# A change to a kernel

A Trainium2 kernel in raw Bass. Each change is traced through the code before it is run; then its result is given, and at the end why.

## The inputs

The reference program's inputs, by name, type and shape:

~~~text
dense_ctx: float32 [512, 16]
ids: int32 [512, 32]
tbl_0: float32 [125000, 16]
tbl_1: float32 [12500, 16]
tbl_2: float32 [125000, 16]
tbl_3: float32 [125000, 16]
tbl_4: float32 [125000, 16]
tbl_5: float32 [1250, 16]
tbl_6: float32 [1250, 16]
tbl_7: float32 [1250, 16]
tbl_8: float32 [1000, 16]
tbl_9: float32 [1000, 16]
tbl_10: float32 [1000, 16]
tbl_11: float32 [12500, 16]
tbl_12: float32 [1250, 16]
tbl_13: float32 [125000, 16]
tbl_14: float32 [1250, 16]
tbl_15: float32 [125000, 16]
tbl_16: float32 [1250, 16]
tbl_17: float32 [125000, 16]
tbl_18: float32 [125000, 16]
tbl_19: float32 [1000, 16]
tbl_20: float32 [1000, 16]
tbl_21: float32 [1250, 16]
tbl_22: float32 [12500, 16]
tbl_23: float32 [1000, 16]
tbl_24: float32 [12500, 16]
tbl_25: float32 [12500, 16]
tbl_26: float32 [1250, 16]
tbl_27: float32 [125000, 16]
tbl_28: float32 [12500, 16]
tbl_29: float32 [1000, 16]
tbl_30: float32 [12500, 16]
tbl_31: float32 [1250, 16]
W_top1: float32 [208, 512]
b_top1: float32 [512]
W_top2: float32 [512, 256]
b_top2: float32 [256]
W_top3: float32 [256, 1]
L0_rec_W0: float32 [32, 32, 64]
L0_rec_W1: float32 [32, 64, 64]
L0_rec_W2: float32 [32, 64, 64]
~~~

## The kernel

This version passes the check below.

~~~python
from contextlib import ExitStack
import numpy as np
import concourse.bass as bass
from concourse import mybir
F32 = mybir.dt.float32
I32 = mybir.dt.int32
ALU = mybir.AluOpType
ACT = mybir.ActivationFunctionType
P = 128
M = 32
D = 16
K = 64
TILE = 512
PAIR = 2 * TILE
BS = PAIR // D
NC = M * K // P
GC = 2
NG = NC // GC
LC = 4
NL = NC // LC
RING = 5
L2_ORDER = [*range(NG - LC // GC, NG), *range(NG - LC // GC)]
P2_POOL = (2, 3, 8, 9, 11)
P2_DVE = ((0, 2), (4, 2), (6, 2), (10, 1))
P2_TURN = {c: n + 3 for n, (first, count) in enumerate(P2_DVE) for c in range(first, first + count)}
P2_DVE_OPS = 2 + len(P2_DVE)
N0 = 4
G0 = N0 // GC
HALF = M // 2
FG = P // HALF
FC = PAIR // FG
ROWS = M + HALF
SLOT = ROWS * PAIR
FJ = M // 2
H1 = 512
H2 = 256
FIRST_SHIFT = 12
def slot_shift(i):
    return (FIRST_SHIFT + i) % NC
def build(nc, fold, row_base, dense_t, ids, table, w0_fwd, w0_bwd, w1, w2, w_top1, b_top1, w_top2, b_top2, w_top3, eye, y):
    NP = ids.shape[1]
    NB = NP // 2
    ND = dense_t.shape[0]
    C1 = H1 // P
    C2 = H2 // P
    NZ = 3
    x0_dram = nc.dram_tensor("x0_scratch", (NP, ROWS, PAIR), F32, kind="Internal").ap()
    with ExitStack() as ctx:
        def sb(name, shape, dt=F32):
            return ctx.enter_context(nc.sbuf_tensor(name, shape, dt))
        def psum(name, shape):
            return ctx.enter_context(nc.psum_tensor(name, shape, F32))
        def sem(name):
            return ctx.enter_context(nc.semaphore(name))
        ids_sb = sb("ids_sb", [P, NP, FJ], I32)
        base_sb = sb("base_sb", [P, FJ], I32)
        rows_sb = sb("rows_sb", [P, NP, FJ], I32)
        gath = [sb(f"gath{q}", [P, FJ * D]) for q in range(2)]
        ident = sb("ident", [P, P])
        x0_t = sb("x0_t", [P, 2 * P])
        x0rep = sb("x0rep", [P, PAIR])
        x0far = sb("x0far", [P, 2, FC])
        x0sh_own = [sb(f"x0sh_own{q}", [P, NC - LC, PAIR]) for q in range(2)]
        x0sh_shared = sb("x0sh_shared", [P, LC, PAIR])
        x2_sb = sb("x2_sb", [P, PAIR])
        ring = sb("ring", [P, RING, GC, PAIR])
        w0_sb = sb("w0_sb", [P, N0 + FG, K])
        w1_sb = sb("w1_sb", [P, NC, K])
        w2_sb = sb("w2_sb", [P, NC, K])
        wt1_sb = sb("wt1_sb", [P, 2, H1])
        fold_sb = sb("fold_sb", [P, K])
        wt2_sb = sb("wt2_sb", [P, C1, H2])
        wt3_sb = sb("wt3_sb", [P, C2])
        bt1_sb = sb("bt1_sb", [P, C1])
        bt2_sb = sb("bt2_sb", [P, C2])
        relu_z = [sb(f"relu_z{l}", [P, TILE]) for l in range(NZ)]
        z = [[sb(f"z{l}_{n}", [P, P]) for n in range(2)] for l in range(NZ)]
        mlp_in_01 = sb("mlp_in_01", [2 * K, P])
        mlp_in_2d = sb("mlp_in_2d", [K + ND, NB, P])
        h1 = sb("h1", [P, C1, P])
        h2 = sb("h2", [P, C2, P])
        y_sb = sb("y_sb", [P, NB])
        w0_bwd_sb = x2_sb[:, 0:(N0 + FG) * K].rearrange("p (c k) -> p c k", k=K)
        acc = [psum(f"acc{n}", [P, TILE]) for n in range(2)]
        x1_ps = psum("x1_ps", [P, PAIR])
        x2_ps = psum("x2_ps", [P, PAIR])
        aux = psum("aux", [P, PAIR])
        x0_ps = aux[:, TILE + 2 * P:PAIR]
        y_ps = aux[:, TILE:TILE + 1]
        ids_in = sem("ids_in")
        base_in = sem("base_in")
        ident_in = sem("ident_in")
        w0_in = sem("w0_in")
        w0b_in = sem("w0b_in")
        w1_in = sem("w1_in")
        w2_in = sem("w2_in")
        mlp_in = sem("mlp_in")
        rows_ready = sem("rows_ready")
        w0_sym = sem("w0_sym")
        gathered = [sem(f"gathered{q}") for q in range(2)]
        transposed = sem("transposed")
        x0_copied = sem("x0_copied")
        x0_stored = [sem(f"x0_stored{q}") for q in range(2)]
        rep_in = sem("rep_in")
        rep_copied = sem("rep_copied")
        far_in = sem("far_in")
        own_in = [[sem(f"own_in{q}_{g}") for g in range(NL - 1)] for q in range(2)]
        first_in = sem("first_in")
        shared_in = sem("shared_in")
        ring_ready = sem("ring_ready")
        ring_used = sem("ring_used")
        far_dve = sem("far_dve")
        far_pool = sem("far_pool")
        far_used = sem("far_used")
        p2_dve = sem("p2_dve")
        p2_pool = sem("p2_pool")
        p2_used = sem("p2_used")
        x1_ready = sem("x1_ready")
        x1_b_ready = sem("x1_b_ready")
        x2_ready = sem("x2_ready")
        x2_sb_ready = sem("x2_sb_ready")
        acc_read = sem("acc_read")
        z_step = sem("z_step")
        z_last = sem("z_last")
        z_added = [sem(f"z_added{l}") for l in range(NZ)]
        z_folded = sem("z_folded")
        mlp_in_ready = sem("mlp_in_ready")
        h1_mm = sem("h1_mm")
        h1_ready = sem("h1_ready")
        h2_mm = sem("h2_mm")
        h2_ready = sem("h2_ready")
        y_mm = sem("y_mm")
        y_ready = sem("y_ready")
        y_out = sem("y_out")
        def x0_chunks(q, c, n):
            if c < NC - LC:
                return x0sh_own[q][:, c:c + n, :]
            return x0sh_shared[:, c - (NC - LC):c - (NC - LC) + n, :]
        PER_PAIR = NG + G0
        def layer1_turn(p, g):
            return G0 + PER_PAIR * p + g
        def layer0_turn(p, n):
            return PER_PAIR * p + n
        def unit(p, layer):
            if p == 0 and layer == 0:
                return 0
            if p == NP - 1 and layer == 2:
                return 3 * p + 2
            return 3 * p + (-1, 1, 3)[layer]
        def bank(p, layer):
            return acc[unit(p, layer) % 2]
        block = ctx.enter_context(nc.Block())
        @block.sync
        def _(sp):
            def wait_stored(p):
                sp.wait_ge(x0_stored[p % 2], 32 * (p // 2 + 1))
            def load_rep(p):
                if p >= 1:
                    sp.wait_ge(rep_copied, p)
                src = bass.AP(x0_dram.tensor, p * SLOT, [[PAIR, M], [4 * PAIR, 4], [1, PAIR]])
                sp.dma_start(x0rep[:], src).then_inc(rep_in, 16)
            def load_far(p):
                if p >= 1:
                    sp.wait_ge(far_used, p)
                src = bass.AP(x0_dram.tensor, p * SLOT, [[FC, P], [HALF * PAIR, 2], [1, FC]])
                sp.dma_start(x0far[:], src).then_inc(far_in, 16)
            def load_shifts(p, c, n, then):
                src = bass.AP(x0_dram.tensor, p * SLOT + slot_shift(c) * PAIR, [[PAIR, M], [0, 4], [1, n * PAIR]])
                sp.dma_start(x0_chunks(p % 2, c, n), src).then_inc(then, 16)
            def load_own(p, g):
                if p >= 2:
                    sp.wait_ge(p2_used, NL * (p - 2) + g + 2)
                load_shifts(p, LC * g, LC, own_in[p % 2][g])
            def load_shared(p):
                if p >= 1:
                    sp.wait_ge(p2_used, NL * (p - 1) + 1)
                load_shifts(p, LC * (NL - 1), LC, shared_in)
            sp.dma_start(ids_sb[:], ids).then_inc(ids_in, 16)
            sp.dma_start(base_sb[:], row_base).then_inc(base_in, 16)
            sp.dma_start(ident[:], eye).then_inc(ident_in, 16)
            sp.dma_start(w0_sb[:], w0_fwd).then_inc(w0_in, 16)
            sp.dma_start(w0_bwd_sb, w0_bwd).then_inc(w0b_in, 16)
            sp.dma_start(w1_sb[:], w1).then_inc(w1_in, 16)
            sp.dma_start(w2_sb[:], w2).then_inc(w2_in, 16)
            sp.dma_start(wt1_sb[:, 0, :], w_top1[0:2 * K, :]).then_inc(mlp_in, 16)
            sp.dma_start(wt1_sb[0:K + ND, 1, :], w_top1[2 * K:NZ * K + ND, :]).then_inc(mlp_in, 16)
            sp.dma_start(fold_sb[:], fold).then_inc(mlp_in, 16)
            sp.dma_start(wt2_sb[:], w_top2.rearrange("(c p) n -> p c n", p=P)).then_inc(mlp_in, 16)
            sp.dma_start(wt3_sb[:], w_top3).then_inc(mlp_in, 16)
            sp.dma_start(bt1_sb[:], b_top1).then_inc(mlp_in, 16)
            sp.dma_start(bt2_sb[:], b_top2).then_inc(mlp_in, 16)
            sp.dma_start(mlp_in_2d[K:K + ND, :, :], dense_t.rearrange("n (i b) -> n i b", b=P)).then_inc(mlp_in, 16)
            wait_stored(0)
            load_rep(0)
            load_shifts(0, 0, GC, first_in)
            load_shifts(0, GC, GC, own_in[0][0])
            load_far(0)
            for g in range(1, NL - 1):
                load_own(0, g)
            load_shared(0)
            wait_stored(1)
            load_rep(1)
            load_far(1)
            load_own(1, 0)
            for g in range(1, NL - 1):
                load_own(1, g)
            for p in range(NP - 1):
                load_shared(p + 1)
                if p + 2 < NP:
                    wait_stored(p + 2)
                    load_rep(p + 2)
                    load_far(p + 2)
                    for g in range(NL - 1):
                        load_own(p + 2, g)
        @block.gpsimd
        def _(pool):
            ahead = [(p, jj) for p in range(NP) for jj in range(FJ)]
            steps = [0]
            def gather(n):
                for p, jj in ahead[:n]:
                    if p >= 2 and jj == 0:
                        pool.wait_ge(transposed, p - 1)
                    pool.indirect_dma_start(
                        out=gath[p % 2][:, D * jj:D * jj + D], out_offset=None, in_=table,
                        in_offset=bass.IndirectOffsetOnAxis(ap=rows_sb[:, p, jj:jj + 1], axis=0),
                    ).then_inc(gathered[p % 2], 16)
                del ahead[:n]
            def add(out, a, b, then):
                nc.gpsimd.tensor_tensor(out, a, b, ALU.add).then_inc(then, 1)
            def sum_z(p, l):
                r = relu_z[l]
                pool.wait_ge(acc_read, unit(p, l) + 1)
                for n in (256, 128):
                    add(r[:, 0:n], r[:, 0:n], r[:, n:2 * n], z_step)
                    steps[0] += 1
                    pool.wait_ge(z_step, steps[0])
                i, q = divmod(p, 2)
                if i >= 2 and q == 0:
                    pool.wait_ge(z_folded, 2 * (i - 1))
                add(z[l][i % 2][:, BS * q:BS * q + BS], r[:, 0:BS], r[:, BS:2 * BS], z_added[l])
            def far_products(p):
                pool.wait_ge(far_in, 16 * (p + 1))
                nc.gpsimd.tensor_tensor(x0far[:, 0, :], x0far[:, 0, :], x0far[:, 1, :], ALU.mult).then_inc(far_pool, 1)
            def layer2(p):
                pool.wait_ge(x2_sb_ready, p + 1)
                for c in P2_POOL:
                    chunk = x0_chunks(p % 2, c, 1)[:, 0, :]
                    nc.gpsimd.tensor_tensor(chunk, chunk, x2_sb[:], ALU.mult).then_inc(p2_pool, 1)
            pool.wait_ge(rows_ready, 1)
            gather(FJ)
            pool.wait_ge(transposed, 1)
            gather(4)
            pool.wait_ge(x0_stored[0], 32)
            gather(4)
            pool.wait_ge(rep_in, 16)
            gather(8)
            for p in range(NP):
                more = 4 if p == 0 else 3
                pool.wait_ge(ring_ready, layer1_turn(p, 0) + 1)
                if p == 0:
                    sum_z(0, 0)
                gather(more)
                pool.wait_ge(ring_ready, layer1_turn(p, 2) + 1)
                if p >= 1:
                    sum_z(p - 1, 2)
                gather(more)
                pool.wait_ge(ring_ready, layer1_turn(p, 4) + 1)
                gather(more)
                pool.wait_ge(ring_ready, layer1_turn(p, 6) + 1)
                gather(more)
                if p + 1 < NP:
                    far_products(p + 1)
                layer2(p)
                sum_z(p, 1)
                if p + 1 < NP:
                    sum_z(p + 1, 0)
                gather(4)
        @block.scalar
        def _(act):
            def spread_tile(src, x, t):
                for half in range(2):
                    last = nc.scalar.activation(x[64 * half:64 * half + 64, TILE * t:TILE * t + TILE],
                                                src[64 * t:64 * t + 64, :], ACT.Relu)
                return last
            def spread(src, x, ready):
                spread_tile(src, x, 0)
                spread_tile(src, x, 1).then_inc(ready, 1)
            def keep_z(src, l):
                nc.scalar.activation(relu_z[l][:], src[:], ACT.Relu).then_inc(acc_read, 1)
            def layer0_done(p):
                act.wait_ge(ring_used, layer0_turn(p, G0 - 1) + 1)
                act.wait_ge(far_used, p + 1)
                if p:
                    act.wait_ge(ring_ready, layer1_turn(p - 1, NG - 1) + 1)
                if p:
                    spread(bank(p, 0), x1_ps, x1_ready)
                    act.wait_ge(z_added[0], p)
                else:
                    spread_tile(bank(0, 0), x1_ps, 0).then_inc(x1_ready, 1)
                    act.wait_ge(x1_b_ready, 1)
                keep_z(bank(p, 0), 0)
            def layer1_done(p):
                act.wait_ge(ring_used, layer1_turn(p, NG - 1) + 1)
                if p:
                    act.wait_ge(p2_dve, P2_DVE_OPS * p)
                for t in range(2):
                    spread_tile(bank(p, 1), x2_ps, t).then_inc(x2_ready, 1)
                if p:
                    act.wait_ge(p2_pool, len(P2_POOL) * p)
                spread(bank(p, 1), x2_sb, x2_sb_ready)
                if p:
                    act.wait_ge(z_added[1], p)
                keep_z(bank(p, 1), 1)
            def layer2_done(p):
                act.wait_ge(p2_used, NL * (p + 1))
                if p:
                    act.wait_ge(z_added[2], p)
                keep_z(bank(p, 2), 2)
            def copy_x0(p):
                act.wait_ge(transposed, p + 1)
                if p:
                    act.wait_ge(x0_stored[(p - 1) % 2], 32 * ((p - 1) // 2 + 1))
                nc.scalar.activation(x0_t[:], x0_ps, ACT.Copy).then_inc(x0_copied, 1)
                act.wait_ge(x0_copied, p + 1)
                q, base = p % 2, p * SLOT
                whole = bass.AP(x0_dram.tensor, base, [[BS, P], [8 * PAIR, 4], [1, BS]])
                act.dma_start(whole, x0_t[:].rearrange("p (g b) -> p g b", b=BS)).then_inc(x0_stored[q], 16)
                wrap = bass.AP(x0_dram.tensor, base + M * PAIR, [[BS, P], [8 * PAIR, 2], [1, BS]])
                act.dma_start(wrap, x0_t[:, 0:P].rearrange("p (g b) -> p g b", b=BS)).then_inc(x0_stored[q], 16)
            def copy_rep(p):
                act.wait_ge(rep_in, 16 * (p + 1))
                for t in range(2):
                    last = nc.scalar.activation(aux[:, TILE * t:TILE * t + TILE], x0rep[:, TILE * t:TILE * t + TILE], ACT.Copy)
                last.then_inc(rep_copied, 1)
            def copy_z01(i):
                act.wait_ge(z_folded, 2 * i + 1)
                if i:
                    act.wait_ge(h1_mm, i)
                nc.scalar.activation(mlp_in_01[:], aux[:, 0:P], ACT.Copy).then_inc(mlp_in_ready, 1)
            def copy_z2(i):
                act.wait_ge(z_folded, 2 * i + 2)
                nc.scalar.activation(mlp_in_2d[0:K, i, :], aux[0:K, P:2 * P], ACT.Copy).then_inc(mlp_in_ready, 1)
            def finish_h1(i):
                act.wait_ge(h1_mm, i + 1)
                if i:
                    act.wait_ge(h2_mm, i)
                for c in range(C1):
                    nc.scalar.activation(h1[:, c, :], aux[:, P * c:P * c + P], ACT.Relu,
                                         bias=bt1_sb[:, c:c + 1]).then_inc(h1_ready, 1)
            def finish_h2(i):
                act.wait_ge(h2_mm, i + 1)
                if i:
                    act.wait_ge(y_mm, i)
                for c in range(C2):
                    last = nc.scalar.activation(h2[:, c, :], aux[:, TILE + P * c:TILE + P * c + P], ACT.Relu,
                                                bias=bt2_sb[:, c:c + 1])
                last.then_inc(h2_ready, 1)
            def finish_y(i):
                act.wait_ge(y_mm, i + 1)
                nc.scalar.activation(y_sb[:, i:i + 1], y_ps, ACT.Copy).then_inc(y_ready, 1)
                act.wait_ge(y_ready, i + 1)
                act.dma_start(y[i * P:i * P + P, :], y_sb[:, i:i + 1]).then_inc(y_out, 16)
            copy_x0(0)
            copy_rep(0)
            layer0_done(0)
            act.wait_ge(mlp_in, 8 * 16)
            for p in range(NP):
                i, q = divmod(p, 2)
                if p == 0:
                    copy_x0(1)
                if q == 0 and i:
                    copy_z01(i - 1)
                    copy_z2(i - 1)
                    act.wait_ge(mlp_in_ready, 2 * i)
                    if i >= 2:
                        act.wait_ge(y_ready, i - 1)
                if q == 1 and i:
                    finish_h2(i - 1)
                    act.wait_ge(h2_ready, i)
                    act.wait_ge(h1_ready, C1 * i)
                if p + 1 < NP:
                    act.wait_ge(x0_copied, p + 2)
                    copy_rep(p + 1)
                layer1_done(p)
                if p + 1 < NP:
                    layer0_done(p + 1)
                if p + 2 < NP:
                    copy_x0(p + 2)
                if q == 0 and i:
                    finish_h1(i - 1)
                if q == 1 and i:
                    finish_y(i - 1)
                layer2_done(p)
            copy_z01(NB - 1)
            copy_z2(NB - 1)
            finish_h1(NB - 1)
            finish_h2(NB - 1)
            finish_y(NB - 1)
            act.wait_ge(y_out, 16 * NB)
        @block.vector
        def _(dve):
            x1_bc = x1_ps[:].unsqueeze(1).broadcast_to([P, GC, PAIR])
            x2_bc = [x2_ps[:].unsqueeze(1).broadcast_to([P, n, PAIR]) for n in (1, 2)]
            def free_turn(turn):
                if turn >= RING:
                    dve.wait_ge(ring_used, turn + 1 - RING)
            def layer0(p):
                q = p % 2
                dve.wait_ge(rep_copied, p + 1)
                for n in range(G0):
                    if p == 0 and n == 0:
                        dve.wait_ge(first_in, 16)
                    else:
                        dve.wait_ge(own_in[q][0], 16 * (p // 2 + 1))
                    turn = layer0_turn(p, n)
                    free_turn(turn)
                    nc.vector.tensor_tensor(ring[:, turn % RING, :, :], x0_chunks(q, GC * n, GC),
                                            aux[:].unsqueeze(1).broadcast_to([P, GC, PAIR]),
                                            ALU.mult).then_inc(ring_ready, 1)
            def layer1(p):
                q = p % 2
                dve.wait_ge(x1_ready, p + 1)
                for g in range(NG):
                    if g * GC // LC == NL - 1:
                        dve.wait_ge(shared_in, 16 * (p + 1))
                    else:
                        dve.wait_ge(own_in[q][g * GC // LC], 16 * (p // 2 + 1))
                    turn = layer1_turn(p, g)
                    free_turn(turn)
                    nc.vector.tensor_tensor(ring[:, turn % RING, :, :], x0_chunks(q, GC * g, GC), x1_bc,
                                            ALU.mult).then_inc(ring_ready, 1)
            def layer2(p):
                for t in range(2):
                    dve.wait_ge(x2_ready, 2 * p + t + 1)
                    half = x0sh_shared[:, :, TILE * t:TILE * t + TILE]
                    x2_half = x2_ps[:, TILE * t:TILE * t + TILE].unsqueeze(1).broadcast_to([P, LC, TILE])
                    nc.vector.tensor_tensor(half, half, x2_half, ALU.mult).then_inc(p2_dve, 1)
                for c, n in P2_DVE:
                    chunk = x0_chunks(p % 2, c, n)
                    nc.vector.tensor_tensor(chunk, chunk, x2_bc[n - 1], ALU.mult).then_inc(p2_dve, 1)
            dve.wait_ge(ids_in, 16)
            dve.wait_ge(base_in, 16)
            nc.vector.tensor_tensor(rows_sb[:], ids_sb[:], base_sb[:].unsqueeze(1).broadcast_to([P, NP, FJ]),
                                    ALU.add).then_inc(rows_ready, 1)
            dve.wait_ge(w0_in, 16)
            dve.wait_ge(w0b_in, 16)
            nc.vector.tensor_tensor(w0_sb[:], w0_sb[:], w0_bwd_sb, ALU.add).then_inc(w0_sym, 1)
            layer0(0)
            dve.wait_ge(far_in, 16)
            nc.vector.tensor_tensor(x0far[:, 0, :], x0far[:, 0, :], x0far[:, 1, :], ALU.mult).then_inc(far_dve, 1)
            dve.wait_ge(far_used, 1)
            for half in range(2):
                last = nc.vector.tensor_scalar(x1_ps[64 * half:64 * half + 64, TILE:PAIR], bank(0, 0)[64:128, :],
                                               0.0, None, ALU.max)
            last.then_inc(x1_b_ready, 1)
            dve.wait_ge(x1_b_ready, 1)
            for p in range(NP):
                layer1(p)
                if p + 1 < NP:
                    layer0(p + 1)
                layer2(p)
            r = relu_z[2]
            dve.wait_ge(acc_read, unit(NP - 1, 2) + 1)
            nc.vector.tensor_tensor(r[:, 0:256], r[:, 0:256], r[:, 256:512], ALU.add).then_inc(z_last, 1)
            dve.wait_ge(z_last, 1)
            nc.vector.tensor_tensor(r[:, 0:128], r[:, 0:128], r[:, 128:256], ALU.add).then_inc(z_last, 1)
            dve.wait_ge(z_last, 2)
            nc.vector.tensor_tensor(z[2][(NB - 1) % 2][:, BS:P], r[:, 0:BS], r[:, BS:P], ALU.add).then_inc(z_added[2], 1)
        @block.tensor
        def _(pe):
            def both(to, w, prod, start, stop):
                for t in range(2):
                    last = nc.tensor.matmul(to[64 * t:64 * t + 64, :], w, prod[:, TILE * t:TILE * t + TILE],
                                            start=start, stop=stop)
                return last
            def keep_busy(n, to):
                for _ in range(n):
                    nc.tensor.matmul(to[:, 0:P], ident[:], ident[:], start=True, stop=True)
            def transpose_x0(p):
                pe.wait_ge(gathered[p % 2], 16 * FJ * (p // 2 + 1))
                if p:
                    pe.wait_ge(x0_copied, p)
                i = p // 2 - 2
                if i >= 0 and p % 2 == 0:
                    pe.wait_ge(y_ready, i)
                if i >= 0 and p % 2:
                    pe.wait_ge(h2_ready, i + 1)
                for jh in range(2):
                    for t in range(2):
                        last = nc.tensor.matmul(x0_ps[64 * t:64 * t + 64, P * jh:P * jh + P],
                                                gath[p % 2][:, P * jh + 64 * t:P * jh + 64 * t + 64], ident[:],
                                                start=True, stop=True)
                last.then_inc(transposed, 1)
            def begin_unit(p, layer):
                if unit(p, layer) >= 2:
                    pe.wait_ge(acc_read, unit(p, layer) - 1)
            def layer0(p):
                to = bank(p, 0)
                begin_unit(p, 0)
                for n in range(G0):
                    turn = layer0_turn(p, n)
                    pe.wait_ge(ring_ready, turn + 1)
                    for c in range(GC):
                        done = both(to, w0_sb[:, GC * n + c, :], ring[:, turn % RING, c, :], n == 0 and c == 0, False)
                    done.then_inc(ring_used, 1)
                if p == 0:
                    pe.wait_ge(far_dve, 1)
                else:
                    pe.wait_ge(far_pool, p)
                for c in range(FG // 2):
                    for t in range(2):
                        done = nc.tensor.matmul(to[64 * t:64 * t + 64, FC * c:FC * c + FC],
                                                w0_sb[:, N0 + FG // 2 * t + c, :], x0far[:, 0, :],
                                                start=False, stop=(c == FG // 2 - 1))
                done.then_inc(far_used, 1)
            def layer1_group(p, g):
                turn = layer1_turn(p, g)
                pe.wait_ge(ring_ready, turn + 1)
                for c in range(GC):
                    done = both(bank(p, 1), w1_sb[:, GC * g + c, :], ring[:, turn % RING, c, :],
                                g == 0 and c == 0, g == NG - 1 and c == GC - 1)
                done.then_inc(ring_used, 1)
            def layer2_group(p, n):
                g = L2_ORDER[n]
                for c in range(GC):
                    if GC * g + c in P2_POOL:
                        pe.wait_ge(p2_pool, len(P2_POOL) * p + P2_POOL.index(GC * g + c) + 1)
                    else:
                        pe.wait_ge(p2_dve, P2_DVE_OPS * p + P2_TURN.get(GC * g + c, 2))
                    done = both(bank(p, 2), w2_sb[:, GC * g + c, :], x0_chunks(p % 2, GC * g + c, 1)[:, 0, :],
                                n == 0 and c == 0, n == NG - 1 and c == GC - 1)
                if (n + 1) * GC % LC == 0:
                    done.then_inc(p2_used, 1)
            def fold_z01(i):
                if i:
                    pe.wait_ge(h1_ready, C1 * i)
                for l in range(2):
                    pe.wait_ge(z_added[l], 2 * (i + 1))
                    last = nc.tensor.matmul(aux[K * l:K * l + K, 0:P], fold_sb[:], z[l][i % 2][:], start=True, stop=True)
                last.then_inc(z_folded, 1)
            def fold_z2(i):
                pe.wait_ge(z_added[2], 2 * (i + 1))
                pe.wait_ge(mlp_in_ready, 2 * i + 1)
                nc.tensor.matmul(aux[0:K, P:2 * P], fold_sb[:], z[2][i % 2][:], start=True, stop=True).then_inc(z_folded, 1)
            def mlp_h1(i):
                pe.wait_ge(mlp_in_ready, 2 * i + 2)
                for n, x in enumerate((mlp_in_01[:], mlp_in_2d[:, i, :])):
                    for c in range(C1):
                        last = nc.tensor.matmul(aux[:, P * c:P * c + P], wt1_sb[0:x.shape[0], n, P * c:P * c + P], x,
                                                start=(n == 0 and c == 0), stop=(n == 1), skip_group_check=True)
                last.then_inc(h1_mm, 1)
            def mlp_h2(i):
                for c in range(C1):
                    pe.wait_ge(h1_ready, C1 * i + c + 1)
                    for n in range(C2):
                        last = nc.tensor.matmul(aux[:, TILE + P * n:TILE + P * n + P], wt2_sb[:, c, P * n:P * n + P],
                                                h1[:, c, :], start=(c == 0 and n == 0), stop=(c == C1 - 1),
                                                skip_group_check=True)
                last.then_inc(h2_mm, 1)
            def mlp_y(i):
                pe.wait_ge(h2_ready, i + 1)
                for c in range(C2):
                    last = nc.tensor.matmul(y_ps, h2[:, c, :], wt3_sb[:, c:c + 1], start=(c == 0), stop=(c == C2 - 1))
                last.then_inc(y_mm, 1)
            pe.wait_ge(ident_in, 16)
            transpose_x0(0)
            keep_busy(48, acc[1])
            pe.wait_ge(w0_sym, 1)
            layer0(0)
            pe.wait_ge(w1_in, 16)
            pe.wait_ge(w2_in, 16)
            pe.wait_ge(mlp_in, 8 * 16)
            for p in range(NP):
                i, q = divmod(p, 2)
                begin_unit(p, 1)
                for g in range(NG):
                    if q == 0 and i and g == 2:
                        fold_z01(i - 1)
                    if q == 0 and i and g == 4:
                        fold_z2(i - 1)
                    if p == 0 and g == 1:
                        transpose_x0(1)
                    if q == 1 and i and g == 2:
                        pe.wait_ge(x0_copied, min(p + 2, NP))
                        mlp_h2(i - 1)
                    layer1_group(p, g)
                if p + 1 < NP:
                    layer0(p + 1)
                begin_unit(p, 2)
                for n in range(NG):
                    if n == 1 and p + 2 < NP:
                        pe.wait_ge(ring_ready, layer0_turn(p + 1, G0 - 1) + 1)
                        transpose_x0(p + 2)
                    if n == 3 and q == 0 and i:
                        pe.wait_ge(ring_ready, layer0_turn(p + 1, G0 - 1) + 1)
                        mlp_h1(i - 1)
                    if n == 4 and q == 1 and i:
                        pe.wait_ge(x0_copied, min(p + 3, NP))
                        if p + 1 < NP:
                            pe.wait_ge(ring_ready, layer0_turn(p + 1, G0 - 1) + 1)
                        mlp_y(i - 1)
                    layer2_group(p, n)
            fold_z01(NB - 1)
            fold_z2(NB - 1)
            keep_busy(3, acc[0])
            mlp_h1(NB - 1)
            keep_busy(4, acc[0])
            mlp_h2(NB - 1)
            mlp_y(NB - 1)
def layer0_rows():
    part, chunk = np.meshgrid(np.arange(P), np.arange(N0 + FG), indexing="ij")
    near = chunk < N0
    a = np.where(near, part // 4 + 4 * (part % 4), part // FG) % M
    b = np.where(near, part // 4 + FIRST_SHIFT + chunk, part // FG + HALF) % M
    used = near | (part % FG == chunk - N0)
    return M * a + b, M * b + a, used, used & (a != b)
def pair_rows(w):
    part, i = np.meshgrid(np.arange(P), np.arange(NC), indexing="ij")
    return np.ascontiguousarray(w[(part // 4 + slot_shift(i)) % M, part % K])
def field_order():
    f2, jj = np.meshgrid(np.arange(2), np.arange(FJ), indexing="ij")
    return 16 * (jj // 8) + 8 * f2 + jj % 8
def kernel(**inputs):
    import concourse.bacc as bacc
    from concourse.bass_utils import run_bass_kernel_spmd
    fwd, bwd, used_fwd, used_bwd = layer0_rows()
    w0 = np.asarray(inputs["L0_rec_W0"]).reshape(M * M, K)
    ids = np.asarray(inputs["ids"])
    tables = [np.asarray(inputs[f"tbl_{f}"]) for f in range(M)]
    first_row = np.cumsum([0] + [t.shape[0] for t in tables])[:M].astype(np.int32)
    fields = field_order()
    zero = np.zeros((), np.float32)
    arrays = {
        "dense_t": np.ascontiguousarray(np.asarray(inputs["dense_ctx"]).T),
        "ids": np.ascontiguousarray(ids.reshape(-1, BS, M)[:, :, fields].transpose(2, 1, 0, 3).reshape(P, -1, FJ)),
        "row_base": np.ascontiguousarray(np.repeat(first_row[fields], BS, axis=0)),
        "table": np.concatenate(tables, axis=0),
        "w0_fwd": np.ascontiguousarray(np.where(used_fwd[:, :, None], w0[fwd], zero)),
        "w0_bwd": np.ascontiguousarray(np.where(used_bwd[:, :, None], w0[bwd], zero)),
        "w1": pair_rows(np.asarray(inputs["L0_rec_W1"])),
        "w2": pair_rows(np.asarray(inputs["L0_rec_W2"])),
        "w_top1": np.ascontiguousarray(inputs["W_top1"]),
        "b_top1": np.ascontiguousarray(np.asarray(inputs["b_top1"]).reshape(-1, P).T),
        "w_top2": np.ascontiguousarray(inputs["W_top2"]),
        "b_top2": np.ascontiguousarray(np.asarray(inputs["b_top2"]).reshape(-1, P).T),
        "w_top3": np.ascontiguousarray(np.asarray(inputs["W_top3"]).reshape(-1, P).T),
        "eye": np.eye(P, dtype=np.float32),
        "fold": np.tile(np.eye(K, dtype=np.float32), (2, 1)),
    }
    nc = bacc.Bacc("TRN2", target_bir_lowering=False, num_devices=1)
    ap = {n: nc.dram_tensor(n, a.shape, mybir.dt.from_np(a.dtype), kind="ExternalInput").ap()
          for n, a in arrays.items()}
    y = nc.dram_tensor("y", (ids.shape[0], 1), F32, kind="ExternalOutput").ap()
    build(nc, ap["fold"], ap["row_base"], ap["dense_t"], ap["ids"], ap["table"], ap["w0_fwd"], ap["w0_bwd"],
          ap["w1"], ap["w2"], ap["w_top1"], ap["b_top1"], ap["w_top2"], ap["b_top2"], ap["w_top3"],
          ap["eye"], y)
    r = run_bass_kernel_spmd(nc, [arrays], core_ids=[0])
    return r.results[0]["y"]
~~~

## The check

Each version is built for the chip and then run in the instruction-level simulator with its race detector on. The run must end, and the outputs must be finite and agree with the reference within bounds. A version can fail by a data race, a semaphore race, a deadlock, NaN or inf, wrong values, a read of memory that it has not written, or a refusal by the build. The simulator fills memory that was never written with NaN and refuses most reads of bytes that still belong to an earlier tile.

## Change 1, to the kernel above

~~~diff
--- before.py
+++ after.py
@@ -20,10 +20,7 @@
 NL = NC // LC
 RING = 5
 L2_ORDER = [*range(NG - LC // GC, NG), *range(NG - LC // GC)]
-P2_POOL = (2, 3, 8, 9, 11)
-P2_DVE = ((0, 2), (4, 2), (6, 2), (10, 1))
-P2_TURN = {c: n + 3 for n, (first, count) in enumerate(P2_DVE) for c in range(first, first + count)}
-P2_DVE_OPS = 2 + len(P2_DVE)
+DEFERRED = 5
 N0 = 4
 G0 = N0 // GC
 HALF = M // 2
@@ -71,12 +68,11 @@
         fold_sb = sb("fold_sb", [P, K])
         wt2_sb = sb("wt2_sb", [P, C1, H2])
         wt3_sb = sb("wt3_sb", [P, C2])
-        bt1_sb = sb("bt1_sb", [P, C1])
         bt2_sb = sb("bt2_sb", [P, C2])
         relu_z = [sb(f"relu_z{l}", [P, TILE]) for l in range(NZ)]
         z = [[sb(f"z{l}_{n}", [P, P]) for n in range(2)] for l in range(NZ)]
         mlp_in_01 = sb("mlp_in_01", [2 * K, P])
-        mlp_in_2d = sb("mlp_in_2d", [K + ND, NB, P])
+        mlp_in_2d = sb("mlp_in_2d", [K + ND + 1, NB, P])
         h1 = sb("h1", [P, C1, P])
         h2 = sb("h2", [P, C2, P])
         y_sb = sb("y_sb", [P, NB])
@@ -95,6 +91,7 @@
         w1_in = sem("w1_in")
         w2_in = sem("w2_in")
         mlp_in = sem("mlp_in")
+        ones_set = sem("ones_set")
         rows_ready = sem("rows_ready")
         w0_sym = sem("w0_sym")
         gathered = [sem(f"gathered{q}") for q in range(2)]
@@ -132,10 +129,30 @@
         y_mm = sem("y_mm")
         y_ready = sem("y_ready")
         y_out = sem("y_out")
+        def h1_ps(i):
+            return x2_ps[:, 0:TILE] if i == NB - 1 else aux[:, 0:TILE]
         def x0_chunks(q, c, n):
             if c < NC - LC:
                 return x0sh_own[q][:, c:c + n, :]
             return x0sh_shared[:, c - (NC - LC):c - (NC - LC) + n, :]
+        def pool_chunks(p):
+            return (2, 3, 8, 9, 11) if p >= NP - 2 else (2, 3, 8, 9)
+        def dve_chunks(p):
+            if p == NP - 1:
+                return ((12, 1), (13, 1), (14, 2), (0, 2), (4, 2), (6, 2), (10, 1))
+            return ((0, 2), (4, 2), (6, 2), (10, 1 if p == NP - 2 else 2))
+        def late_dve_chunks(p):
+            return dve_chunks(p)[2:] if p == NP - 2 else ()
+        def dve_steps(p):
+            return len(dve_chunks(p)) + (0 if p == NP - 1 else 2)
+        def p2_dve_until(p, c):
+            done = sum(dve_steps(n) for n in range(p))
+            if c >= NC - LC and p < NP - 1:
+                return done + 2
+            late = [n for n, (first, count) in enumerate(dve_chunks(p)) if first <= c < first + count]
+            return done + dve_steps(p) - len(dve_chunks(p)) + late[0] + 1
+        def p2_pool_until(p, c):
+            return sum(len(pool_chunks(n)) for n in range(p)) + pool_chunks(p).index(c) + 1
         PER_PAIR = NG + G0
         def layer1_turn(p, g):
             return G0 + PER_PAIR * p + g
@@ -144,10 +161,14 @@
         def unit(p, layer):
             if p == 0 and layer == 0:
                 return 0
-            if p == NP - 1 and layer == 2:
-                return 3 * p + 2
+            if p >= NP - 2 and layer:
+                return {(NP - 2, 1): 3 * NP - 5, (NP - 1, 1): 3 * NP - 3, (NP - 2, 2): 3 * NP - 2, (NP - 1, 2): 3 * NP - 1}[p, layer]
             return 3 * p + (-1, 1, 3)[layer]
         def bank(p, layer):
+            if p == NP - 1 and layer == 2:
+                return x1_ps[:, 0:TILE]
+            if p >= NP - 2 and layer:
+                return acc[layer - 1] if p == NP - 2 and layer == 2 else acc[(NP - 1 - p) % 2]
             return acc[unit(p, layer) % 2]
         block = ctx.enter_context(nc.Block())
         @block.sync
@@ -187,8 +208,9 @@
             sp.dma_start(fold_sb[:], fold).then_inc(mlp_in, 16)
             sp.dma_start(wt2_sb[:], w_top2.rearrange("(c p) n -> p c n", p=P)).then_inc(mlp_in, 16)
             sp.dma_start(wt3_sb[:], w_top3).then_inc(mlp_in, 16)
-            sp.dma_start(bt1_sb[:], b_top1).then_inc(mlp_in, 16)
+            sp.dma_start(wt1_sb[K + ND:K + ND + 1, 1, :], b_top1).then_inc(mlp_in, 16)
             sp.dma_start(bt2_sb[:], b_top2).then_inc(mlp_in, 16)
+            sp.wait_ge(ones_set, 1)
             sp.dma_start(mlp_in_2d[K:K + ND, :, :], dense_t.rearrange("n (i b) -> n i b", b=P)).then_inc(mlp_in, 16)
             wait_stored(0)
             load_rep(0)
@@ -243,7 +265,7 @@
                 nc.gpsimd.tensor_tensor(x0far[:, 0, :], x0far[:, 0, :], x0far[:, 1, :], ALU.mult).then_inc(far_pool, 1)
             def layer2(p):
                 pool.wait_ge(x2_sb_ready, p + 1)
-                for c in P2_POOL:
+                for c in pool_chunks(p):
                     chunk = x0_chunks(p % 2, c, 1)[:, 0, :]
                     nc.gpsimd.tensor_tensor(chunk, chunk, x2_sb[:], ALU.mult).then_inc(p2_pool, 1)
             pool.wait_ge(rows_ready, 1)
@@ -261,7 +283,7 @@
                     sum_z(0, 0)
                 gather(more)
                 pool.wait_ge(ring_ready, layer1_turn(p, 2) + 1)
-                if p >= 1:
+                if 1 <= p < NP - 1:
                     sum_z(p - 1, 2)
                 gather(more)
                 pool.wait_ge(ring_ready, layer1_turn(p, 4) + 1)
@@ -271,6 +293,8 @@
                 if p + 1 < NP:
                     far_products(p + 1)
                 layer2(p)
+                if p == NP - 1:
+                    break
                 sum_z(p, 1)
                 if p + 1 < NP:
                     sum_z(p + 1, 0)
@@ -302,11 +326,12 @@
             def layer1_done(p):
                 act.wait_ge(ring_used, layer1_turn(p, NG - 1) + 1)
                 if p:
-                    act.wait_ge(p2_dve, P2_DVE_OPS * p)
+                    act.wait_ge(p2_dve, sum(dve_steps(n) for n in range(p)) - len(late_dve_chunks(p - 1)))
                 for t in range(2):
                     spread_tile(bank(p, 1), x2_ps, t).then_inc(x2_ready, 1)
                 if p:
-                    act.wait_ge(p2_pool, len(P2_POOL) * p)
+                    act.wait_ge(p2_pool, sum(len(pool_chunks(n)) for n in range(p)))
+                    act.wait_ge(p2_dve, sum(dve_steps(n) for n in range(p)))
                 spread(bank(p, 1), x2_sb, x2_sb_ready)
                 if p:
                     act.wait_ge(z_added[1], p)
@@ -344,9 +369,7 @@
                 act.wait_ge(h1_mm, i + 1)
                 if i:
                     act.wait_ge(h2_mm, i)
-                for c in range(C1):
-                    nc.scalar.activation(h1[:, c, :], aux[:, P * c:P * c + P], ACT.Relu,
-                                         bias=bt1_sb[:, c:c + 1]).then_inc(h1_ready, 1)
+                nc.scalar.activation(h1[:], h1_ps(i).rearrange("p (c n) -> p c n", n=P), ACT.Relu).then_inc(h1_ready, 1)
             def finish_h2(i):
                 act.wait_ge(h2_mm, i + 1)
                 if i:
@@ -377,7 +400,7 @@
                 if q == 1 and i:
                     finish_h2(i - 1)
                     act.wait_ge(h2_ready, i)
-                    act.wait_ge(h1_ready, C1 * i)
+                    act.wait_ge(h1_ready, i)
                 if p + 1 < NP:
                     act.wait_ge(x0_copied, p + 2)
                     copy_rep(p + 1)
@@ -388,6 +411,10 @@
                     copy_x0(p + 2)
                 if q == 0 and i:
                     finish_h1(i - 1)
+                if p == NP - 2:
+                    continue
+                if p == NP - 1:
+                    layer2_done(p - 1)
                 if q == 1 and i:
                     finish_y(i - 1)
                 layer2_done(p)
@@ -432,12 +459,33 @@
             def layer2(p):
                 for t in range(2):
                     dve.wait_ge(x2_ready, 2 * p + t + 1)
+                    if p == NP - 1:
+                        continue
                     half = x0sh_shared[:, :, TILE * t:TILE * t + TILE]
                     x2_half = x2_ps[:, TILE * t:TILE * t + TILE].unsqueeze(1).broadcast_to([P, LC, TILE])
                     nc.vector.tensor_tensor(half, half, x2_half, ALU.mult).then_inc(p2_dve, 1)
-                for c, n in P2_DVE:
+                for c, n in dve_chunks(p):
+                    if (c, n) in late_dve_chunks(p):
+                        continue
                     chunk = x0_chunks(p % 2, c, n)
                     nc.vector.tensor_tensor(chunk, chunk, x2_bc[n - 1], ALU.mult).then_inc(p2_dve, 1)
+            def layer2_late(p):
+                dve.wait_ge(x2_sb_ready, p + 1)
+                for c, n in late_dve_chunks(p):
+                    chunk = x0_chunks(p % 2, c, n)
+                    nc.vector.tensor_tensor(chunk, chunk, x2_sb[:].unsqueeze(1).broadcast_to([P, n, PAIR]),
+                                            ALU.mult).then_inc(p2_dve, 1)
+            def sum_z(p, l, no):
+                r = relu_z[l]
+                dve.wait_ge(acc_read, unit(p, l) + 1)
+                nc.vector.tensor_tensor(r[:, 0:256], r[:, 0:256], r[:, 256:512], ALU.add).then_inc(z_last, 1)
+                dve.wait_ge(z_last, 2 * no + 1)
+                nc.vector.tensor_tensor(r[:, 0:128], r[:, 0:128], r[:, 128:256], ALU.add).then_inc(z_last, 1)
+                dve.wait_ge(z_last, 2 * no + 2)
+                q = p % 2
+                nc.vector.tensor_tensor(z[l][p // 2 % 2][:, BS * q:BS * q + BS], r[:, 0:BS], r[:, BS:P],
+                                        ALU.add).then_inc(z_added[l], 1)
+            nc.vector.memset(mlp_in_2d[K:K + ND + 1, :, :], 1.0).then_inc(ones_set, 1)
             dve.wait_ge(ids_in, 16)
             dve.wait_ge(base_in, 16)
             nc.vector.tensor_tensor(rows_sb[:], ids_sb[:], base_sb[:].unsqueeze(1).broadcast_to([P, NP, FJ]),
@@ -458,14 +506,11 @@
                 layer1(p)
                 if p + 1 < NP:
                     layer0(p + 1)
+                else:
+                    layer2_late(p - 1)
                 layer2(p)
-            r = relu_z[2]
-            dve.wait_ge(acc_read, unit(NP - 1, 2) + 1)
-            nc.vector.tensor_tensor(r[:, 0:256], r[:, 0:256], r[:, 256:512], ALU.add).then_inc(z_last, 1)
-            dve.wait_ge(z_last, 1)
-            nc.vector.tensor_tensor(r[:, 0:128], r[:, 0:128], r[:, 128:256], ALU.add).then_inc(z_last, 1)
-            dve.wait_ge(z_last, 2)
-            nc.vector.tensor_tensor(z[2][(NB - 1) % 2][:, BS:P], r[:, 0:BS], r[:, BS:P], ALU.add).then_inc(z_added[2], 1)
+            sum_z(NP - 2, 2, 0)
+            sum_z(NP - 1, 1, 1)
         @block.tensor
         def _(pe):
             def both(to, w, prod, start, stop):
@@ -492,8 +537,12 @@
                                                 start=True, stop=True)
                 last.then_inc(transposed, 1)
             def begin_unit(p, layer):
-                if unit(p, layer) >= 2:
-                    pe.wait_ge(acc_read, unit(p, layer) - 1)
+                if p == NP - 1 and layer == 2:
+                    pe.wait_ge(ring_ready, layer1_turn(p, NG - 1) + 1)
+                elif p == NP - 1 and layer == 1:
+                    pe.wait_ge(acc_read, unit(p, 0) + 1)
+                elif unit(p, layer) >= 2:
+                    pe.wait_ge(acc_read, unit(p, 1) + 1 if layer == 2 else unit(p, layer) - 1)
             def layer0(p):
                 to = bank(p, 0)
                 begin_unit(p, 0)
@@ -523,17 +572,17 @@
             def layer2_group(p, n):
                 g = L2_ORDER[n]
                 for c in range(GC):
-                    if GC * g + c in P2_POOL:
-                        pe.wait_ge(p2_pool, len(P2_POOL) * p + P2_POOL.index(GC * g + c) + 1)
+                    if GC * g + c in pool_chunks(p):
+                        pe.wait_ge(p2_pool, p2_pool_until(p, GC * g + c))
                     else:
-                        pe.wait_ge(p2_dve, P2_DVE_OPS * p + P2_TURN.get(GC * g + c, 2))
+                        pe.wait_ge(p2_dve, p2_dve_until(p, GC * g + c))
                     done = both(bank(p, 2), w2_sb[:, GC * g + c, :], x0_chunks(p % 2, GC * g + c, 1)[:, 0, :],
                                 n == 0 and c == 0, n == NG - 1 and c == GC - 1)
                 if (n + 1) * GC % LC == 0:
                     done.then_inc(p2_used, 1)
             def fold_z01(i):
                 if i:
-                    pe.wait_ge(h1_ready, C1 * i)
+                    pe.wait_ge(h1_ready, i)
                 for l in range(2):
                     pe.wait_ge(z_added[l], 2 * (i + 1))
                     last = nc.tensor.matmul(aux[K * l:K * l + K, 0:P], fold_sb[:], z[l][i % 2][:], start=True, stop=True)
@@ -542,16 +591,31 @@
                 pe.wait_ge(z_added[2], 2 * (i + 1))
                 pe.wait_ge(mlp_in_ready, 2 * i + 1)
                 nc.tensor.matmul(aux[0:K, P:2 * P], fold_sb[:], z[2][i % 2][:], start=True, stop=True).then_inc(z_folded, 1)
+            def fold_last_z2():
+                pe.wait_ge(z_added[2], NP - 1)
+                nc.tensor.matmul(aux[0:K, P:P + BS], fold_sb[:], z[2][(NB - 1) % 2][:, 0:BS], start=True, stop=True)
+                pe.wait_ge(acc_read, unit(NP - 1, 2) + 1)
+                for d in range(TILE // BS):
+                    last = nc.tensor.matmul(aux[0:K, P + BS:2 * P], fold_sb[:], relu_z[2][:, BS * d:BS * d + BS],
+                                            start=(d == 0), stop=(d == TILE // BS - 1))
+                last.then_inc(z_folded, 1)
+            def mlp_h1_01(i):
+                for c in range(C1):
+                    nc.tensor.matmul(h1_ps(i)[:, P * c:P * c + P], wt1_sb[:, 0, P * c:P * c + P], mlp_in_01[:],
+                                     start=(c == 0), stop=False, skip_group_check=True)
+            def mlp_h1_2d(i):
+                rows = K + ND + 1
+                for c in range(C1):
+                    last = nc.tensor.matmul(h1_ps(i)[:, P * c:P * c + P], wt1_sb[0:rows, 1, P * c:P * c + P],
+                                            mlp_in_2d[0:rows, i, :], start=False, stop=True, skip_group_check=True)
+                last.then_inc(h1_mm, 1)
             def mlp_h1(i):
                 pe.wait_ge(mlp_in_ready, 2 * i + 2)
-                for n, x in enumerate((mlp_in_01[:], mlp_in_2d[:, i, :])):
-                    for c in range(C1):
-                        last = nc.tensor.matmul(aux[:, P * c:P * c + P], wt1_sb[0:x.shape[0], n, P * c:P * c + P], x,
-                                                start=(n == 0 and c == 0), stop=(n == 1), skip_group_check=True)
-                last.then_inc(h1_mm, 1)
+                mlp_h1_01(i)
+                mlp_h1_2d(i)
             def mlp_h2(i):
+                pe.wait_ge(h1_ready, i + 1)
                 for c in range(C1):
-                    pe.wait_ge(h1_ready, C1 * i + c + 1)
                     for n in range(C2):
                         last = nc.tensor.matmul(aux[:, TILE + P * n:TILE + P * n + P], wt2_sb[:, c, P * n:P * n + P],
                                                 h1[:, c, :], start=(c == 0 and n == 0), stop=(c == C1 - 1),
@@ -586,8 +650,11 @@
                     layer1_group(p, g)
                 if p + 1 < NP:
                     layer0(p + 1)
+                if p == NP - 1:
+                    for n in range(DEFERRED, NG):
+                        layer2_group(p - 1, n)
                 begin_unit(p, 2)
-                for n in range(NG):
+                for n in range(DEFERRED if p == NP - 2 else NG):
                     if n == 1 and p + 2 < NP:
                         pe.wait_ge(ring_ready, layer0_turn(p + 1, G0 - 1) + 1)
                         transpose_x0(p + 2)
@@ -601,10 +668,13 @@
                         mlp_y(i - 1)
                     layer2_group(p, n)
             fold_z01(NB - 1)
-            fold_z2(NB - 1)
+            keep_busy(4, acc[0])
+            fold_last_z2()
+            pe.wait_ge(mlp_in_ready, 2 * NB - 1)
+            mlp_h1_01(NB - 1)
+            pe.wait_ge(mlp_in_ready, 2 * NB)
+            mlp_h1_2d(NB - 1)
             keep_busy(3, acc[0])
-            mlp_h1(NB - 1)
-            keep_busy(4, acc[0])
             mlp_h2(NB - 1)
             mlp_y(NB - 1)
 def layer0_rows():
@@ -640,7 +710,7 @@
         "w1": pair_rows(np.asarray(inputs["L0_rec_W1"])),
         "w2": pair_rows(np.asarray(inputs["L0_rec_W2"])),
         "w_top1": np.ascontiguousarray(inputs["W_top1"]),
-        "b_top1": np.ascontiguousarray(np.asarray(inputs["b_top1"]).reshape(-1, P).T),
+        "b_top1": np.ascontiguousarray(np.asarray(inputs["b_top1"]).reshape(1, -1)),
         "w_top2": np.ascontiguousarray(inputs["W_top2"]),
         "b_top2": np.ascontiguousarray(np.asarray(inputs["b_top2"]).reshape(-1, P).T),
         "w_top3": np.ascontiguousarray(np.asarray(inputs["W_top3"]).reshape(-1, P).T),
~~~

### Trace

1. The diff, hunk by hunk.
 - Constants: the `P2_*` tables go and `DEFERRED = 5` arrives.
 - `bt1_sb` goes. `mlp_in_2d` gains a row. `ones_set` is added.
 - New helpers: `h1_ps`, `pool_chunks`, `dve_chunks`, `late_dve_chunks`, `dve_steps`, `p2_dve_until` and `p2_pool_until`.
 - `unit` and `bank` change for the last two pairs, and `x1_ps[:, 0:TILE]` becomes an accumulator.
 - SP: `b_top1` goes into row K+ND of `wt1_sb`, and the dense DMA waits on `ones_set`.
 - Pool: new chunk list, `sum_z(NP-2, 2)` dropped, `break` in the last trip.
 - ACT: `p2_dve` waits, single-step `finish_h1`, `layer2_done(NP-2)` postponed.
 - DVE: `layer2`, `layer2_late`, `sum_z`, memset.
 - PE: `begin_unit`, `layer2_group`, `fold_last_z2`, split `mlp_h1`, deferred groups, new tail.
 - Host: `b_top1` has shape (1, 512).

2. Constants: NC=16, NG=8, NL=4, G0=2, `L2_ORDER`=[6,7,0,1,2,3,4,5]. NP is even because NB=NP//2 pairs cover it.
 - Chunk cover for p < NP-2: DVE 0,1,4,5,6,7,10,11 and Pool 2,3,8,9, with 12-15 by halves.
 - NP-2: DVE 0,1,4,5,6,7,10 and Pool 2,3,8,9,11.
 - NP-1: DVE also takes 12, 13 and (14,2), which is shared slots 2:4.
 - Every chunk is multiplied once.

3. Does `p2_dve` count right? Steps are 6, 6 and 7 for p < NP-2, NP-2 and NP-1. For NP-2, chunk 6 gives 6(NP-2)+2+2+1, the fifth step, issued by `layer2_late`. For NP-1, chunk 12 gives 6(NP-1)+1. DVE issues them in that order, so the values match.

4. Can x2 be overwritten early? For p=NP-1, ACT waits for 6(NP-1)-2 before `x2_ps`, which covers every reader of `x2_ps` in pair NP-2. The late ops read `x2_sb`, and ACT waits for the full 6(NP-1) and all Pool steps before rewriting it. DVE reaches the late ops after `layer1(NP-1)` without needing x2 of NP-1, so no cycle forms.

5. Do units match the ACT order? At NP-2: 3NP-5 for layer 1, then 3NP-4 for layer 0 of NP-1. The last trip gives 3NP-3 (NP-1,1), 3NP-2 (NP-2,2) and 3NP-1 (NP-1,2). `keep_z` runs in exactly that order.

6. Banks:
 - (NP-2,0), (NP-2,1) and (NP-2,2) use acc[1].
 - (NP-3,2), (NP-1,0) and (NP-1,1) use acc[0].
 - `begin_unit(NP-2,2)` waits 3NP-4, so (NP-2,1) was read.
 - `begin_unit(NP-1,1)` waits 3NP-3, so (NP-1,0) was read.
 - acc[1] holds the open group across layer 1 of NP-1, and nothing else writes it, so groups n=5..7 accumulate properly.
 - `x1_ps` is reused after `ring_ready` of the last layer-1 multiply, its last DVE reader.

7. Do the early groups of NP-2 use late chunks? n=0..4 are groups 6,7,0,1,2, chunks 12-15 and 0-5. Chunks 6-11 fall in n=5..7. `p2_used` reaches 4(NP-2)+1 at n=1, which is what `load_shared(NP-1)` needs. The last value 4(NP-1) comes before `begin_unit(NP-1,2)`, so `layer2_done(NP-2)` can finish.

8. Two engines now increment `z_added[1]` and `z_added[2]`. DVE's add for (NP-2,2) follows `acc_read` 3NP-1, which ACT posts after `z_added[2]` >= NP-2; layer 1 is alike with NP-1. The increments are therefore ordered. The missing `z_folded` guard in DVE's `sum_z` is covered, since ACT passed `copy_z2(NB-3)` and `copy_z01(NB-3)` before those `acc_read` increments. `z_last` values 1,2,3,4 match.

9. Ones row: DVE memsets rows 64 to K+ND, `ones_set` reaches SP, then the dense DMA overwrites K..K+ND-1. `mlp_in` still gets eight increments of 16. Row K+ND of `wt1_sb` is written by the `b_top1` DMA under the same semaphore. Bias times 1.0 gives the right term.

10. `h1_ready` now counts one per i, and all waiters were changed. `h1_ps(NB-1)` is the first bank of `x2_ps`. PE has already waited for all DVE steps of NP-1, so its readers are finished. Starting only at c=0 is right: the bank's bits are cleared and other columns overwrite first.

11. The tail of PE and ACT. The old `fold_z2` had `pe.wait_ge(mlp_in_ready, 2 * i + 1)` before its write to `aux[0:K, P:2 * P]`. `fold_last_z2` has only `pe.wait_ge(z_added[2], NP - 1)` and `pe.wait_ge(acc_read, unit(NP - 1, 2) + 1)`. Which access does the lost wait protect? ACT's `copy_z01` reads `aux[:, 0:P]`. Both ranges lie in the first 512 fp32 columns of `aux`, one 2 KiB bank. The fold writes partitions 0-63, which the copy also reads.

12. Is the pair ordered some other way? PE posts `z_folded` = 2(NB-1)+1 in `fold_z01(NB-1)`, then issues four busy matmuls and the fold. ACT runs `layer2_done(NP-1)`, whose `keep_z` raises `acc_read` to 3NP, and next issues `copy_z01(NB-1)`, which needs only that `z_folded`. PE's eight matmuls `d=0..7` wait for the same 3NP. Thus the increment that frees PE also precedes ACT's copy directly, and both start together. The first PE wait on `mlp_in_ready` (2NB-1) stands after `fold_last_z2`. Nothing orders the copy before the fold, or the fold before it, since the fold's `z_folded` is awaited only by `copy_z2`.

13. Disjoint columns do not help. The Trainium skill's PSUM page says a TensorE write and a ScalarE read in one bank and quadrant at the same time collide, whatever the addresses, and that guarding must go by bank and quadrant. Values of the fold itself are sound: eight 64-column blocks summed equal the old tree sum.

14. Remaining tail: `mlp_h1_01` goes to `x2_ps`, away from `copy_z2`'s bank. `keep_busy` writes acc[0] after its last reader, known through `z_added[1]` = NP. `mlp_h2` uses the second `aux` bank, whose earlier readers precede the final `acc_read`.

15. Forecast: counts, banks and chunk cover hold up, and no cycle was found. The one fault is the unordered PE write and ACT read of the first `aux` bank at the tail, on schedules where both are released by `acc_read` = 3NP. A PSUM bank conflict is expected to be reported first.

Verdict before the run: it fails with a data race (chance of passing: 10 in 100).

### Result

The version failed with a data race.

~~~text
PsumBankConflict: PSUM bank conflict (core 0): Activation READ(aux) and the earlier PE WRITE(aux) both use PSUM bank 6, partitions 0-31, and nothing orders them: the earlier instruction is PE instruction #790 and engine Activation is only synchronized with PE instructions through #785.
Prior Instruction I-2574 :  PE Matmult wait:S[z_added2]>=7 out=[dt.float32@aux_set+128:[[1024, 64], [1, 64]]] in=[dt.float32@z2_1_set:[[128, 128], [1, 64]], dt.float32@fold_sb_set:[[64, 128], [1, 64]]] start_tensor_calc=True stop_tensor_calc=True tile_size=(128, 64) tile_position=(0, 0) 
Current Instruction I-1118 : ACT Activation wait:S[h1_mm]>=3 out=[dt.float32@mlp_in_01_set:[[128, 128], [1, 128]]] in=[dt.float32@aux_set:[[1024, 128], [1, 128]], 0, 1, 0] func=ActivationFunctionType.Copy  update:S[mlp_in_ready]++1
~~~

## Trying a fix

Steps 11 and 12 found it: with NB = 4, PE #790 is the `z_added2` >= 7 fold, ahead of the eight, and I-1118 is `copy_z01(3)`. The existing wait for `mlp_in_ready` >= 7 must precede both sets of folds, so it moves above `fold_last_z2()`.

~~~diff
--- before.py
+++ after.py
@@ -670,6 +670,6 @@
             fold_z01(NB - 1)
             keep_busy(4, acc[0])
+            pe.wait_ge(mlp_in_ready, 2 * NB - 1)
             fold_last_z2()
-            pe.wait_ge(mlp_in_ready, 2 * NB - 1)
             mlp_h1_01(NB - 1)
             pe.wait_ge(mlp_in_ready, 2 * NB)
~~~

Seventh `mlp_in_ready` increment is posted by `copy_z01(3)` itself, so every fold into bank 6 follows that read, and `mlp_h1_01` stays covered. The new risk is a cycle, but the copy needs only `z_folded` >= 7 from `fold_z01(3)` and `h1_mm` >= 3, both posted earlier by PE. `copy_z2(3)` still waits for `z_folded` >= 8. A hidden fault later in the tail is the smaller remaining risk. Chance of passing: 88 in 100.

The patched version passed the check.

The run confirms that the moved wait closes the conflict, and the simulator reports no other fault; the patched version was not run on a chip. It cures the fault. The forecast's "every fold into bank 6 follows that read" is false: `fold_z01(3)` comes before it. The first fold loses its lead over the last `keep_z`. It could instead precede the increment of `fold_z01(3)`, with the wait before the eight.

## Why change 1 failed

The old `fold_z2` was protected by `pe.wait_ge(mlp_in_ready, 2 * i + 1)` ahead of its write. The deciding rule, in the message and in the Trainium skill's PSUM page, is that two engines must be ordered per bank and quadrant, whatever the columns.

On a chip, an overlap in time would raise `PSUM_COLLISION` and can return wrong data, per that page; not run.

The trace in hindsight. Steps 11 to 13 decided it. Step 12 is false in saying the copy "needs only that `z_folded`": `copy_z01(3)` also has `act.wait_ge(h1_mm, i)`, though that earlier event orders nothing here. Step 15 limits the fault to "schedules where both are released by `acc_read` = 3NP": the reported matmul needs only `z_added[2]` >= 7 and precedes the wait for 24. The eight later matmuls were open to the same conflict, but are not the reported pair. The patched version keeps the new counts, banks and chunk split, so its result agrees with steps 2 to 10 for the simulator.

To carry over. When a PSUM fold is rewritten and a wait on the consumer's copy is dropped or moved later, check that each new matmul is ordered against the other engines' reads and writes of the whole bank and quadrant, not only of the same columns.
